# A change to a kernel

A Trainium2 kernel in raw Bass. Each change is traced through the code before it is run; then its result is given, and at the end why.

## The inputs

From the reference program:

~~~python
kernel_name = 'mk_adj_resnorm_d2_adj_r2_625ab3'
~~~

The reference program's inputs, by name, type and shape:

~~~text
x: float32 [8, 1024, 256]
adj: float32 [8, 1024, 1024]
L0_gnn_W1: float32 [512, 256]
L0_gnn_b1: float32 [512]
L0_gnn_gamma: float32 [512]
L0_gnn_beta: float32 [512]
L0_gnn_W2: float32 [256, 512]
L0_gnn_b2: float32 [256]
L1_gnn_W: float32 [256, 512]
~~~

## The kernel

This version passes the check below. Parts that the changes do not touch are left out, as marked.

~~~python
from contextlib import ExitStack
import concourse.bass as bass
from concourse import mybir
F32 = mybir.dt.float32
F32R = mybir.dt.float32r
BF16 = mybir.dt.bfloat16
ALU = mybir.AluOpType
ACT = mybir.ActivationFunctionType
P = 128
NORM_EPS = 1e-5
DEG_EPS = 1e-6
TINY = 1.1754944e-38
PRODUCT_BANKS = {
# ... lines 14 to 23 left out
SPLIT = 4096.0
ROUND_DOWN = 1.0 - 0.5 / SPLIT
TRANSPOSE_BANKS = (6, 7)
N_BANKS = 8
# ... lines 28 to 31 left out
H_SLOTS = 3
DN_LAG = 3
def graph_net(nc, x, adj, W1, b1, gamma, beta, W2, b2, WL, out):
    B, C, D = x.shape
    DH = W1.shape[0]
    NT = C // P
    ND = D // P
    NH = DH // P
    CH = 512
    NCH = C // CH
    assert NCH == 2 and NT == 8 and ND == 2 and NH == 4
    Q = 32
    NB = P // Q
    RB = C // NB
# ... lines 46 to 56 stand in the diff
    fills = [0] * N_BANKS
    turn = [0]
    def add_job(stage, tile):
        if stage in PRODUCT_BANKS:
            bank = PRODUCT_BANKS[stage][tile]
        else:
            bank = TRANSPOSE_BANKS[turn[0] % 2]
            turn[0] += 1
        bank_of[stage, tile] = bank
# ... lines 66 to 90 left out
    with ctx:
        at = [(nc.sbuf_base + 63) // 64 * 64]
        def place(name, shape, dt, offset=None):
            n = 4 if dt != BF16 else 2
            for d in shape[1:]:
                n *= d
            if offset is None:
                offset = at[0]
                at[0] += (n + 63) // 64 * 64
            return nc.alloc_sbuf_tensor_at(name, shape, dt, offset=offset), offset, offset + (n + 63) // 64 * 64
        raw, raw_at, _ = place("raw", [P, NT, C], F32)
        H, _, _ = place("H", [P, NT, C], F32R)
        adjT, _, _ = place("adjT", [P, NT, C], F32)
        HT, HT_at, _ = place("HT", [P, NT, C], F32R)
# ... lines 105 to 111 stand in the diff
        W1_high, _, _ = place("W1_high", [P, ND, DH], F32R)
        W1_low, _, _ = place("W1_low", [P, ND, DH], F32R)
        W1_cross, _, _ = place("W1_cross", [P, ND, DH], F32R)
        gW2T, _, _ = place("gW2T", [P, NH, D], F32)
        WLT, _, _ = place("WLT", [P, ND, 2 * D], F32)
        b1_row, _, _ = place("b1_row", [P, DH], F32)
        b2_row, _, _ = place("b2_row", [P, D], F32)
        bW2_row, _, _ = place("bW2_row", [P, D], F32)
        q_f32, q_at, _ = place("q_f32", [P, 2, D], F32)
        x1T, _, _ = place("x1T", [P, 2, ND, P], F32, q_at)
        ident, _, _ = place("ident", [P, P], F32)
        small, _, _ = place("small", [P, 20, NT], F32)
        z_high, _, nxt = place("z_high", [P, ND, C], F32R, raw_at)
        z_low, _, nxt = place("z_low", [P, ND, C], F32R, nxt)
        z_cross, _, nxt = place("z_cross", [P, ND, C], F32R, nxt)
        hrow, _, nxt = place("hrow", [P, H_SLOTS, DH], F32, nxt)
        assert nxt <= raw_at + 4 * NT * C
        xnT, _, _ = place("xnT", [P, 2, NH, P], F32, w_row_at)
        HB_TILE = NT // 2
        hbias, _, _ = place("hbias", [P, 2, DH], F32, x_lo_at + 4 * HB_TILE * D)
        adjB, _, _ = place("adjB", [P, NT, NB, RB], F32, raw_at)
        yv, _, nxt = place("yv", [P, NT, YP], F32, HT_at)
# ... lines 134 to 159 stand in the diff
        bank_full = [sem(f"bank_full{n}") for n in range(N_BANKS)]
        bank_empty = [sem(f"bank_empty{n}") for n in range(N_BANKS)]
        raw_loaded = [sem(f"raw_loaded{n}") for n in range(NT // 2)]
        adjB_loaded = [sem(f"adjB_loaded{n}") for n in range(NT)]
        adjT_ready, x_hi_half = (sem(n) for n in ("adjT_ready", "x_hi_half"))
        x_loaded, w_loaded, W2_loaded, W1_loaded, WL_loaded, rows_loaded, bias_loaded, table_loaded = (
            sem(n) for n in ("x_loaded", "w_loaded", "W2_loaded", "W1_loaded", "WL_loaded",
                              "rows_loaded", "bias_loaded",
                              "table_loaded"))
        ident_zero, ident_ready, eps_ready, ones_ready, x_split, x_hi_done, xb_part, xb_ready = (
            sem(n) for n in ("ident_zero", "ident_ready", "eps_ready", "ones_ready", "x_split", "x_hi_done",
                             "xb_part", "xb_ready"))
        q_hi_done, q_split, y_ones = (sem(n) for n in ("q_hi_done", "q_split", "y_ones"))
        H_ready, HT_ready, dn_ready, rDn_part, rDn_ready = (
            sem(n) for n in ("H_ready", "HT_ready", "dn_ready", "rDn_part", "rDn_ready"))
        be_done, rBe_ready, m_hi_done = (sem(n) for n in ("be_done", "rBe_ready", "m_hi_done"))
        relu_done = sem("relu_done")
        z_high_done, z_cross_done, hbias_done = (sem(n) for n in ("z_high_done", "z_cross_done", "hbias_done"))
        W1_high_done, W1_low_done, W1_low_scaled, W1_cross_done = (
# ... lines 179 to 192 stand in the diff
        def full(stage, tile, b):
            n = bank_of[stage, tile]
            return bank_full[n], b * fills[n] + (setup_fills[n] + nth[stage, tile] + 1)
        def emptied(stage, tile, b):
            n = bank_of[stage, tile]
            return bank_empty[n], b * fills[n] + (setup_empties[n] + nth[stage, tile] + 1)
        def free(stage, tile, b):
            n = bank_of[stage, tile]
            return bank_empty[n], b * fills[n] + (setup_empties[n] + nth[stage, tile])
        def fills_bank(ins, stage, tile):
            ins.then_inc(bank_full[bank_of[stage, tile]], 1)
        def empties_bank(ins, stage, tile):
            ins.then_inc(bank_empty[bank_of[stage, tile]], 1)
# ... lines 206 to 211 left out
        def _(sp):
            def load_raw(b, j):
                for a in range(NB):
                    sp.dma_start(raw[a * Q:(a + 1) * Q, 2 * j:2 * j + 2, :],
                                 adj[b, a * RB + 2 * j * Q:a * RB + (2 * j + 2) * Q, :]
                                 .rearrange("(t r) e -> r t e", r=Q)).then_inc(raw_loaded[j], 16)
# ... lines 218 to 221 left out
            def load_adjB(b, t):
                rows = adj[b, :, :].rearrange("(k t r) e -> t r k e", k=NB, t=NT)
                for a in range(NB):
                    sp.dma_start(adjB[a * Q:(a + 1) * Q, t, :, :], rows[t, :, :, a * RB:(a + 1) * RB])\
                      .then_inc(adjB_loaded[t], 16)
            def load_x(b):
                for a in range(NB):
                    sp.dma_start(x_in[a * Q:(a + 1) * Q, :, :],
# ... lines 230 to 245 stand in the diff
            sp.dma_start(b2_row[:, :], b2.partition_broadcast(P)).then_inc(bias_loaded, 16)
            def graph(b, more, first):
                if more:
                    sp.wait_ge(xb_ready, b * NT + NT)
                    sp.wait_ge(x_split, b * NT + NT)
                    load_x(b + 1)
                    sp.wait_ge(*full("Q", NT - 1, b))
# ... lines 253 to 256 left out
                    for t in range(NT):
                        sp.wait_ge(H_ready, (b + 1) * NT + t + 1)
                        sp.wait_ge(dn_ready, (b + 1) * NT + t + 1)
                        load_adjB(b + 1, t)
                for j in range(NT // 2):
                    sp.wait_ge(normed["o"], b * NT + 2 * j + 2)
                    if first:
                        sp.dma_start(out[b, 2 * j * P:(2 * j + 2) * P, :].rearrange("(t p) d -> p t d", p=P),
                                     xres[:, 2 * j:2 * j + 2, :]).then_inc(out_stored, 16)
                    else:
                        for a in range(NB):
                            sp.dma_start(out[b, a * RB + 2 * j * Q:a * RB + (2 * j + 2) * Q, :]
                                         .rearrange("(t r) d -> r t d", r=Q),
                                         xres[a * Q:(a + 1) * Q, 2 * j:2 * j + 2, :]).then_inc(out_stored, 16)
# ... lines 271 to 274 left out
            sp.wait_ge(out_stored, OUT_0 + OUT_B * (B - 1))
        @block.gpsimd
        def _(pool):
            nc.gpsimd.memset(ident[:, :], 0.0).then_inc(ident_zero, 1)
            nc.gpsimd.memset(x_hi[:, :, D:DP].bitcast(F32), 1.0).then_inc(ones_ready, 1)
            nc.gpsimd.memset(eps_c, NORM_EPS).then_inc(eps_ready, 1)
            pool.wait_ge(ident_zero, 1)
            nc.gpsimd.affine_select(out=ident[:, :], in_=ident[:, :], compare_op=ALU.not_equal, fill=1.0,
                                    base=0, pattern=[[-1, P]], channel_multiplier=1).then_inc(ident_ready, 1)
            def split_x(b):
                pool.wait_ge(x_hi_done, b + 1)
                for t in range(NT):
                    nc.gpsimd.tensor_tensor(x_lo[:, t, :], x_in[:, t, :], x_hi[:, t, 0:D].bitcast(F32), ALU.subtract)\
# ... lines 288 to 312 stand in the diff
                    nc.gpsimd.tensor_tensor(xres[:, t, :], x_in[:, t, :], x_in[:, t, :], ALU.add).then_inc(xb_part, 1)
                for t in range(NT):
                    pool.wait_ge(xb_part, b * NT + t + 1)
                    nc.gpsimd.tensor_tensor(xres[:, t, :], xres[:, t, :], b2_row[:, :], ALU.add).then_inc(xb_ready, 1)
            residual(0)
            def graph(b, more):
                def split_q(i):
                    pool.wait_ge(q_hi_done, b * NT + i + 1)
                    if i == HB_TILE:
                        pool.wait_ge(*emptied("P", NT - 1, b))
                    nc.gpsimd.tensor_tensor(x_lo[:, i, :], q_f32[:, i % 2, :], x_hi[:, i, 0:D].bitcast(F32),
                                            ALU.subtract).then_inc(q_split, 1)
                for s in range(NT + LAG_Q):
                    if s < NT:
                        pool.wait_ge(*emptied("M", s, b))
# ... lines 328 to 333 left out
                    split_x(b + 1)
                    pool.wait_ge(out_stored, b * OUT_B + OUT_0)
                    residual(b + 1)
# ... lines 337 to 342 stand in the diff
                act.wait_ge(x_loaded, b * IN_B + IN_0)
                nc.scalar.activation(x_hi[:, :, 0:D], x_in[:, :, :], ACT.Copy).then_inc(x_hi_done, 1)
            def split_first_x_hi():
                act.wait_ge(x_loaded, IN_0)
                nc.scalar.activation(x_hi[:, 0:NT // 2, 0:D], x_in[:, 0:NT // 2, :], ACT.Copy).then_inc(x_hi_half, 1)
                nc.scalar.activation(x_hi[:, NT // 2:NT, 0:D], x_in[:, NT // 2:NT, :], ACT.Copy)\
                  .then_inc(x_hi_done, 1)
            def take_weights(turn, targets):
# ... lines 351 to 377 stand in the diff
                nc.scalar.activation(m_hi[:, e, :], bank(stage, e)[:, 0:D], ACT.Identity, scale=rBe[:, e:e + 1])\
                  .then_inc(m_hi_done, 1)
            def root(norm, which, std, i, b):
                act.wait_ge(var_done[norm], b * NT + i + 1)
                nc.scalar.activation(std[:, i:i + 1], mv[:, which, i, 1:2], ACT.Sqrt, bias=eps_c)\
                  .then_inc(std_done[norm], 1)
            def take_adjT(c):
                for half in range(2):
                    tb = TRANSPOSE_BANKS[half]
                    act.wait_ge(bank_full[tb], adj_turn(c) + 1)
# ... lines 388 to 419 stand in the diff
                    act.wait_ge(dn_ready, b * NT + NT)
                    for d in range(ND):
                        act.wait_ge(*full("S2", ch * ND + d, b))
                        nc.scalar.activation(z_high[:, d, ch * CH:(ch + 1) * CH], bank("S2", ch * ND + d)[:, :], ACT.Copy,
                                             scale=ROUND_DOWN).then_inc(z_high_done, 1)
                def take_x_hi(i):
                    act.wait_ge(*emptied("Q", i, b))
                    nc.scalar.activation(x_hi[:, i, 0:D], q_f32[:, i % 2, :], ACT.Copy).then_inc(q_hi_done, 1)
                take_z_high(0)
                act.wait_ge(rDn_ready, b * 2 + 2)
                for s in range(NT + LAG_Q):
                    if s == max(SECOND_CHUNK):
                        take_z_high(1)
                    if s < NT:
                        act.wait_ge(*full("M", s, b))
                        empties_bank(nc.scalar.activation(hbias[:, s % 2, :], bank("M", s)[:, :], ACT.Identity,
# ... lines 436 to 448 stand in the diff
                          .then_inc(relu_done, 1)
                take_x_hi(NT - 1)
                for e in range(NT):
                    take_m_hi("S3", e, b, NT + e)
                if more:
                    split_x_hi(b + 1)
                def take_x1T(i):
                    act.wait_ge(*full("TX", i, b))
                    empties_bank(nc.scalar.activation(x1T[:, i % 2, :, :].rearrange("p k c -> p (k c)"),
                                                      bank("TX", i)[:, 0:D], ACT.Copy), "TX", i)
                for i in range(NT - 2):
                    root("1", 1, std_1, i, b)
                take_x1T(0)
                take_x1T(1)
                root("1", 1, std_1, NT - 2, b)
# ... lines 464 to 478 stand in the diff
                    for e in range(NT):
                        take_m_hi("S1", e, b + 1, e)
            over_graphs(act, graph)
        @block.vector
        def _(dve):
            def build_first_H(c):
                dve.wait_ge(raw_loaded[c // 2], IN_0)
                nc.vector.tensor_scalar(H[:, c, :], raw[:, c, :], 0.0, None, ALU.not_equal).then_inc(H_ready, 1)
# ... lines 487 to 491 left out
            def sum_Dn(c, b, into):
# ... lines 493 to 497 left out
                nc.vector.scalar_tensor_tensor(out=into[:, :], in0=raw[:, c, :], scalar=0.0, in1=w_row[:, :],
                                               op0=ALU.not_equal, op1=ALU.mult,
                                               accum_out=dn[:, c:c + 1]).then_inc(dn_ready, 1)
            def build_rDn(b):
# ... lines 502 to 507 left out
                nc.vector.tensor_tensor(rDn, dn_inv, dn_pos, ALU.mult).then_inc(rDn_part, 1)
                dve.wait_ge(rDn_part, b * 4 + 4)
                nc.vector.tensor_scalar(rDn_main, rDn, 1.0 + 1.0 / SPLIT, None, ALU.mult).then_inc(rDn_ready, 1)
                nc.vector.tensor_scalar(rDn_cross, rDn, -1.0 / SPLIT, None, ALU.mult).then_inc(rDn_ready, 1)
            def inverse_root(norm, std, rstd, i, b):
                dve.wait_ge(std_done[norm], b * NT + i + 1)
                nc.vector.reciprocal(rstd[:, i:i + 1], std[:, i:i + 1]).then_inc(rstd_done[norm], 1)
            def centre(norm, which, rows, rstd, i, b):
                dve.wait_ge(rstd_done[norm], b * NT + i + 1)
                nc.vector.tensor_scalar(rows, rows, mv[:, which, i, 0:1], rstd[:, i:i + 1],
                                        ALU.subtract, ALU.mult).then_inc(normed[norm], 1)
            def moments(norm, which, src, i, b):
                nc.vector.bn_stats(stats[:, i, :], src)
                dve.drain()
                nc.vector.bn_aggr(mv[:, which, i, :], stats[:, i, :]).then_inc(var_done[norm], 1)
# ... lines 523 to 527 left out
            def build_HT_columns(c):
                for tb in TRANSPOSE_BANKS:
                    dve.wait_ge(bank_empty[tb], adj_turn(c) + 1)
                nc.vector.tensor_scalar(HT[:, :, c * P:(c + 1) * P], adjT[:, :, c * P:(c + 1) * P], 0.0, None,
                                        ALU.not_equal).then_inc(HT_ready, 1)
            def transpose_blocks(t, b):
                dve.wait_ge(adjB_loaded[t], (b - 1) * (16 * NB) + 16 * NB)
                nc.vector.transpose(adjT[:, :, t * P:(t + 1) * P],
                                    adjB[:, t, :, :].rearrange("p k (j c) -> p j k c", c=Q)).then_inc(adjT_ready, 1)
# ... lines 537 to 554 stand in the diff
                  .then_inc(be_done, 1)
                dve.wait_ge(be_done, b * NT + e + 1)
                nc.vector.reciprocal(rBe[:, e:e + 1], be_safe[:, e:e + 1]).then_inc(rBe_ready, 1)
            def split_first_x_lo(tiles):
                for t in tiles:
                    nc.vector.tensor_tensor(x_lo[:, t, :], x_in[:, t, :], x_hi[:, t, 0:D].bitcast(F32), ALU.subtract)\
                      .then_inc(x_split, 1)
            dve.wait_ge(x_hi_half, 1)
            split_first_x_lo(range(NT // 2))
# ... lines 564 to 587 stand in the diff
            def graph(b, more):
                dve.wait_ge(bias_loaded, 16 * 2)
                dve.wait_ge(rDn_ready, b * 2 + 2)
                def take_z_low(ch):
                    for d in range(ND):
                        dve.wait_ge(z_high_done, b * (NCH * ND) + ch * ND + d + 1)
                        cols = slice(ch * CH, (ch + 1) * CH)
                        empties_bank(nc.vector.tensor_tensor(
                            z_low[:, d, cols], bank("S2", ch * ND + d)[:, :], z_high[:, d, cols].bitcast(F32),
                            ALU.subtract), "S2", ch * ND + d)
                def take_z_cross(ch):
                    for d in range(ND):
                        dve.wait_ge(*emptied("S2", ch * ND + d, b))
                        cols = slice(ch * CH, (ch + 1) * CH)
                        nc.vector.scalar_tensor_tensor(
                            out=z_cross[:, d, cols], in0=z_low[:, d, cols].bitcast(F32), scalar=-SPLIT,
                            in1=z_high[:, d, cols].bitcast(F32), op0=ALU.mult, op1=ALU.add).then_inc(z_cross_done, 1)
                def take_q(i):
# ... lines 606 to 615 stand in the diff
                    if s == max(SECOND_CHUNK):
                        take_z_low(1)
                    if s > LAG_Q:
                        take_q(s - LAG_Q - 1)
# ... lines 620 to 633 stand in the diff
                if more:
                    dve.wait_ge(q_split, b * NT + NT)
# ... lines 636 to 640 left out
                for i in range(NT + 1):
                    if i < NT:
                        dve.wait_ge(*full("S4", i, b))
# ... lines 644 to 664 stand in the diff
                        build_H_tile(c, b + 1)
                        if c >= NT - DN_LAG:
                            sum_Dn(c, b + 1, unread_V)
                    build_rDn(b + 1)
                for i in range(NT + 1):
                    if i < NT:
                        dve.wait_ge(*full("L", i, b))
                        nc.vector.tensor_scalar(deg_safe[:, i:i + 1], bank("L", i)[:, D:D + 1], DEG_EPS, None,
# ... lines 673 to 678 left out
                    if i > 0:
                        centre("o", 2, xres[:, i - 1, :], rstd_o, i - 1, b)
                    if i < NT:
                        dve.wait_ge(rdeg_done, b * NT + i + 1)
                        empties_bank(nc.vector.scalar_tensor_tensor(
# ... lines 684 to 690 stand in the diff
                        dve.wait_ge(sum_done, b * NT + i + 1)
                        moments("o", 2, xres[:, i, :], i, b)
# ... lines 693 to 704 left out
        def _(pe):
            mm = nc.tensor.matmul
            pe.wait_ge(ident_ready, 1)
            def transpose_weights(turn, fours):
                for tb, four in zip(TRANSPOSE_BANKS, fours):
                    if turn > 0:
                        pe.wait_ge(bank_empty[tb], turn)
# ... lines 712 to 720 stand in the diff
                    for part in range(parts):
                        lhsT, rhs = operands(k, i, part)
                        last = mm(bank(stage, i)[:, 0:n_cols], lhsT, rhs, start=(k == 0 and part == 0),
                                  stop=(k == NT - 1 and part == parts - 1))
                    if k == NT - 1:
                        fills_bank(last, stage, i)
# ... lines 727 to 740 left out
            def s1_step(e, c, b):
# ... lines 742 to 744 left out
                for n, args in enumerate((hi, lo) if c < NT - 1 else (lo, hi)):
                    last = mm(*args, start=(c == 0 and n == 0), stop=(c == NT - 1 and n == 1))
                if c == NT - 1:
                    fills_bank(last, "S1", e)
            def transpose_adj(c):
                for half, tb in enumerate(TRANSPOSE_BANKS):
                    pe.wait_ge(bank_empty[tb], adj_turn(c))
                    for k in range(4):
                        kt = half * 4 + k
                        last = nc.tensor.transpose(banks[tb][:, k * P:(k + 1) * P],
                                                   raw[:, c, kt * P:(kt + 1) * P], ident[:, :])
                    last.then_inc(bank_full[tb], 1)
            n_side = TRANSPOSE_BANKS[0]
            for c in range(NT):
                pe.wait_ge(H_ready, c + 1)
                pe.wait_ge(x_split, c + 1)
                for e in range(n_side):
# ... lines 762 to 787 stand in the diff
                        job = ch * ND + d
                        if k == 0:
                            pe.wait_ge(*free("S2", job, b))
                        for n, m in enumerate((m_hi, m_lo)):
                            last = mm(bank("S2", job)[:, :], m[:, k, d * P:(d + 1) * P],
# ... lines 793 to 796 left out
                for k in range(NT):
                    pe.wait_ge(HT_ready, b * NT + max(NT // NCH, k + 1))
                    pe.wait_ge(*emptied("S1", k, b))
                    s2_step(0, k)
                pe.wait_ge(HT_ready, b * NT + NT)
                for s in range(NT + LAG_Q):
                    for k in SECOND_CHUNK.get(s, ()):
                        s2_step(1, k)
                    if s < NT:
# ... lines 806 to 811 left out
                        for d in range(ND):
                            last = mm(bank("M", s)[:, :], z_cross[:, d, nodes], W1_cross[:, d, :],
                                      start=(d == 0), stop=(d == ND - 1))
                        fills_bank(last, "M", s)
                        pe.wait_ge(*free("P", s, b))
                        for d in range(ND):
                            mm(bank("P", s)[:, :], z_high[:, d, nodes], W1_high[:, d, :], start=(d == 0), stop=False)
                            last = mm(bank("P", s)[:, :], z_low[:, d, nodes], W1_low[:, d, :],
                                      start=False, stop=(d == ND - 1))
                        fills_bank(last, "P", s)
# ... lines 822 to 828 stand in the diff
                        fills_bank(last, "TH", i)
                    i = s - LAG_Q
                    if 0 <= i < NT:
                        pe.wait_ge(*free("Q", i, b))
                        pe.wait_ge(*emptied("TH", i, b))
                        for k in range(NH):
                            last = mm(bank("Q", i)[:, 0:D], xnT[:, i % 2, k, :], gW2T[:, k, :],
                                      start=(k == 0), stop=(k == NH - 1))
# ... lines 837 to 843 stand in the diff
                    fills_bank(last, "TX", i)
                tiled("S3", b, D, lambda c: pe.wait_ge(q_split, b * NT + c + 1), 2,
                      lambda c, e, part: (H_columns(c, e), (x_hi, x_lo)[part][:, c, 0:D]))
                tiled("S4", b, D, lambda e: pe.wait_ge(*emptied("S3", e, b)), 2,
                      lambda e, i, part: (HT[:, e, i * P:(i + 1) * P], (m_hi, m_lo)[part][:, e, :]),
                      before_last=lambda: (transpose_x1(0), transpose_x1(1)))
                for i in range(NT):
                    pe.wait_ge(*free("V", i, b))
                    pe.wait_ge(*emptied("TX", i, b))
                    for d in range(ND):
                        last = mm(bank("V", i)[:, :], x1T[:, i % 2, d, :], WLT[:, d, :],
# ... lines 855 to 859 left out
                tiled("L", b, D + 1, lambda j: pe.wait_ge(*emptied("V", j, b)), 1,
                      lambda j, i, part: (adjT[:, j, i * P:(i + 1) * P], yv[:, j, D:YP]))
                if more:
                    pe.wait_ge(x_split, (b + 1) * NT + NT)
                    for e in range(NT):
                        pe.wait_ge(*free("S1", e, b + 1))
# ... lines 866 to 871 left out
def kernel(**inputs):
# ... lines 873 to 878 left out
    for name in _INS:
        a = _np.ascontiguousarray(inputs[name])
        arrays[f"in_{name}_dram"] = a
        args.append(nc.dram_tensor(f"in_{name}_dram", a.shape, _mybir.dt.from_np(a.dtype), kind="ExternalInput").ap())
    shape = inputs['x'].shape
    args.append(nc.dram_tensor("out_0_dram", shape, _mybir.dt.from_np(_np.dtype('float32')),
# ... lines 885 to 888 left out
~~~

## The check

Each version is built for the chip and then run in the instruction-level simulator with its race detector on. The run must end, and the outputs must be finite and agree with the reference within bounds. A version can fail by a data race, a semaphore race, a deadlock, NaN or inf, wrong values, a read of memory that it has not written, or a refusal by the build. The simulator fills memory that was never written with NaN and refuses most reads of bytes that still belong to an earlier tile.

## Change 1, to the kernel above

~~~diff
--- before.py
+++ after.py
@@ -46,11 +46,13 @@
     assert RB == Q * NT
     DP = D + 2
     YP = 2 * D + 1
-    WL_TURN, W1_TURN, W2_TURN, BW2_TURN = 0, 2, 2 + NT, 3 + NT
+    W_FILLS = 3
+    W2_TURN, W1_TURN, WL_TURN = 0, 2, 4
+    BW2_BANK = 5
     def adj_turn(c):
-        return 1 if c == 0 else 2 + c
-    setup_fills = [0, 0, 0, 0, 0, 0, 4 + NT, 3 + NT]
-    setup_empties = [1, 1, 1, 1, 1, 1, 4 + NT, 3 + NT]
+        return c + min(c + 1, W_FILLS)
+    setup_fills = [0, 0, 0, 0, 0, 1, W_FILLS + NT, W_FILLS + NT]
+    setup_empties = [1, 1, 1, 1, 1, 1, W_FILLS + NT, W_FILLS + NT]
     IN_0, IN_B = 16, 16 * NB
     OUT_0, OUT_B = 16 * (NT // 2), 16 * NB * (NT // 2)
     bank_of, nth = {}, {}
@@ -105,7 +107,7 @@
         x_hi, _, _ = place("x_hi", [P, NT, DP], F32R)
         x_lo, x_lo_at, _ = place("x_lo", [P, NT, D], F32R)
         m_hi, m_hi_at, _ = place("m_hi", [P, NT, D], F32R)
-        m_lo, m_lo_at, _ = place("m_lo", [P, NT, D], F32R)
+        m_lo, _, _ = place("m_lo", [P, NT, D], F32R)
         x_in, _, _ = place("x_in", [P, NT, D], F32)
         xres, xres_at, _ = place("xres", [P, NT, D], F32)
         w_row, w_row_at, _ = place("w_row", [P, C], F32)
@@ -134,26 +136,20 @@
         o_f32, _, nxt = place("o_f32", [P, 2, D], F32, nxt)
         unread_V, _, _ = place("unread_V", [P, C], F32, nxt)
         unread, _, _ = place("unread", [P, C], BF16, q_at)
-        W1n, _, nxt = place("W1n", [P, NH, D], F32, m_lo_at)
-        W1T_0, _, nxt = place("W1T_0", [P, DH], F32, nxt)
-        W2n_0, _, _ = place("W2n_0", [P, DH], F32, nxt)
-        WLn, _, nxt = place("WLn", [P, ND, 2 * D], F32, m_hi_at)
-        W1T_1, _, nxt = place("W1T_1", [P, DH], F32, nxt)
-        W2n_1, _, _ = place("W2n_1", [P, DH], F32, nxt)
-        W1T, W2n = (W1T_0, W1T_1), (W2n_0, W2n_1)
-        gamma_row, _, nxt = place("gamma_row", [P, DH], F32, xres_at)
-        beta_row, _, nxt = place("beta_row", [P, DH], F32, nxt)
-        W2b, _, nxt = place("W2b", [P, DH], F32, nxt)
-        bW2_wide, _, _ = place("bW2_wide", [P, ND, P], F32, nxt)
+        W1n, _, nxt = place("W1n", [P, NH, D], F32, m_hi_at)
+        W2n, _, nxt = place("W2n", [P, ND, DH], F32, nxt)
+        WLn, _, nxt = place("WLn", [P, ND, 2 * D], F32, nxt)
+        W2T, _, _ = place("W2T", [P, NH, D], F32, nxt)
+        beta_wide, _, _ = place("beta_wide", [P, NH, P], F32, HT_at)
+        W1T, _, _ = place("W1T", [P, ND, DH], F32, xres_at)
         def col(n):
             return small[:, n, :]
         (dn, dn_pos, dn_safe, dn_inv, rDn, be_safe, rBe, deg_safe, rdeg, std_h, rstd_h, std_1, rstd_1,
-         std_o, rstd_o, neg_mean_1, rDn_main, rDn_cross) = (col(n) for n in (*range(16), 18, 19))
-        eps_c, bW2_c, gW2_sum, gW2_off = (
-            small[:, 16, 0:1], small[:, 16, 1:1 + ND], small[:, 16, 1 + ND:1 + 2 * ND], small[:, 17, 1:1 + ND])
+         std_o, rstd_o, gb, rDn_main, rDn_cross) = (col(n) for n in (*range(16), 18, 19))
+        gamma_c, beta_c, eps_c = gb[:, 0:NH], gb[:, NH:2 * NH], small[:, 16, 0:1]
         stats, _, _ = place("stats", [P, NT, 6], F32)
         mv, _, _ = place("mv", [P, 3, NT, 2], F32)
-        assert at[0] <= nc.sbuf_usable_end, (at[0], nc.sbuf_usable_end)
+        assert NT >= 2 * NH and at[0] <= nc.sbuf_usable_end, (at[0], nc.sbuf_usable_end)
         banks = [ctx.enter_context(nc.psum_tensor(f"bank{n}", [P, 512], F32)) for n in range(N_BANKS)]
         def sem(name):
             return ctx.enter_context(nc.semaphore(name))
@@ -179,14 +175,12 @@
             sem(n) for n in ("W1_high_done", "W1_low_done", "W1_low_scaled", "W1_cross_done"))
         deg_done, rdeg_done, o_done, sum_done = (sem(n) for n in ("deg_done", "rdeg_done", "o_done", "sum_done"))
         norms = ("h", "1", "o")
-        neg_mean_done = sem("neg_mean_done")
         stats_done = sem("stats_done")
         var_done = {n: sem(f"var_done_{n}") for n in norms}
         std_done = {n: sem(f"std_done_{n}") for n in norms}
         rstd_done = {n: sem(f"rstd_done_{n}") for n in norms}
-        normed = {n: sem(f"normed_{n}") for n in ("1", "o")}
-        WL_centred, W2_product, W2_sum, W2_off, W2_centred, bW2_wide_done = (
-            sem(n) for n in ("WL_centred", "W2_product", "W2_sum", "W2_off", "W2_centred", "bW2_wide_done"))
+        normed = {n: sem(f"normed_{n}") for n in norms}
+        W2T_scaled, beta_wide_done = sem("W2T_scaled"), sem("beta_wide_done")
         out_stored = sem("out_stored")
         def bank(stage, tile):
             return banks[bank_of[stage, tile]]
@@ -230,16 +224,13 @@
                                  x[b, a * RB:(a + 1) * RB, :].rearrange("(t r) d -> r t d", r=Q)).then_inc(x_loaded, 16)
             def load_w(b):
                 sp.dma_start(w_row[:, :], adj[b, 0, :].partition_broadcast(P)).then_inc(w_loaded, 16)
-            sp.dma_start(WLn[:, :, :], WL.rearrange("(t p) d -> p t d", p=P)).then_inc(WL_loaded, 16)
+            sp.dma_start(W2n[:, :, :], W2.rearrange("(t p) d -> p t d", p=P)).then_inc(W2_loaded, 16)
             sp.dma_start(x_in[:, :, :], x[0, :, :].rearrange("(t p) d -> p t d", p=P)).then_inc(x_loaded, 16)
             load_first_rows(0)
             sp.dma_start(W1n[:, :, :], W1.rearrange("(t p) d -> p t d", p=P)).then_inc(W1_loaded, 16)
+            sp.dma_start(WLn[:, :, :], WL.rearrange("(t p) d -> p t d", p=P)).then_inc(WL_loaded, 16)
             load_first_rows(1)
             load_first_rows(2)
-            for o in range(ND):
-                sp.dma_start(W2n[o][:, :], W2[o * P:(o + 1) * P, :]).then_inc(W2_loaded, 16)
-            sp.dma_start(beta_row[:, :], beta.partition_broadcast(P)).then_inc(rows_loaded, 16)
-            sp.dma_start(gamma_row[:, :], gamma.partition_broadcast(P)).then_inc(rows_loaded, 16)
             load_w(0)
             load_first_rows(3)
             sp.dma_start(b1_row[:, :], b1.partition_broadcast(P)).then_inc(bias_loaded, 16)
@@ -288,25 +279,15 @@
                       .then_inc(x_split, 1)
             for d in range(ND):
                 pool.wait_ge(W1_high_done, d + 1)
-                nc.gpsimd.tensor_tensor(W1_low[:, d, :], W1T[d][:, :], W1_high[:, d, :].bitcast(F32), ALU.subtract)\
+                nc.gpsimd.tensor_tensor(W1_low[:, d, :], W1T[:, d, :], W1_high[:, d, :].bitcast(F32), ALU.subtract)\
                   .then_inc(W1_low_done, 1)
             for d in range(ND):
                 pool.wait_ge(W1_low_scaled, d + 1)
                 nc.gpsimd.tensor_tensor(W1_cross[:, d, :], W1_high[:, d, :].bitcast(F32),
                                         W1_low[:, d, :].bitcast(F32), ALU.subtract).then_inc(W1_cross_done, 1)
-            pool.wait_ge(W2_loaded, 16 * ND)
-            pool.wait_ge(rows_loaded, 16 * 2)
-            for o in range(ND):
-                if o > 0:
-                    pool.wait_ge(W2_sum, o)
-                nc.gpsimd.tensor_tensor(W2b[:, :], W2n[o][:, :], beta_row[:, :], ALU.mult).then_inc(W2_product, 1)
-            for o in range(ND):
-                pool.wait_ge(W2_product, o + 1)
-                nc.gpsimd.tensor_tensor(W2n[o][:, :], W2n[o][:, :], gamma_row[:, :], ALU.mult).then_inc(W2_product, 1)
             pool.wait_ge(x_loaded, IN_0)
             pool.wait_ge(bias_loaded, 16 * 2)
-            pool.wait_ge(bW2_wide_done, ND)
-            pool.wait_ge(bank_full[TRANSPOSE_BANKS[0]], BW2_TURN + 1)
+            pool.wait_ge(W1_low_done, ND)
             pool.wait_ge(HT_ready, NT)
             def residual(b):
                 for t in range(NT):
@@ -337,6 +318,10 @@
             over_graphs(pool, graph)
         @block.scalar
         def _(act):
+            act.dma_start(beta_c, beta.rearrange("(k p) -> p k", p=P), allow_slow_non_contiguous=True)\
+               .then_inc(rows_loaded, 16)
+            act.dma_start(gamma_c, gamma.rearrange("(k p) -> p k", p=P), allow_slow_non_contiguous=True)\
+               .then_inc(rows_loaded, 16)
             act.wait_ge(eps_ready, 1)
             nc.scalar.activation(small[:, 17, 0:1], eps_c, ACT.Sqrt).then_inc(table_loaded, 1)
             def split_x_hi(b):
@@ -351,27 +336,8 @@
                 for tb, target in zip(TRANSPOSE_BANKS, targets):
                     act.wait_ge(bank_full[tb], turn + 1)
                     nc.scalar.activation(target, banks[tb][:, :], ACT.Copy).then_inc(bank_empty[tb], 1)
-            def sum_W2_beta():
-                for o in range(ND):
-                    act.wait_ge(W2_product, o + 1)
-                    nc.scalar.activation(W2b[:, :], W2b[:, :], ACT.Copy, accum_out=bW2_c[:, o:o + 1]).then_inc(W2_sum, 1)
-            def centre_W2():
-                for o in range(ND):
-                    act.wait_ge(W2_product, ND + o + 1)
-                    nc.scalar.activation(W2n[o][:, :], W2n[o][:, :], ACT.Copy, accum_out=gW2_sum[:, o:o + 1])\
-                      .then_inc(W2_sum, 1)
-                act.wait_ge(W2_sum, 2 * ND)
-                nc.scalar.activation(gW2_off, gW2_sum, ACT.Copy, scale=-1.0 / DH).then_inc(W2_off, 1)
-                act.wait_ge(W2_off, 1)
-                for o in range(ND):
-                    nc.scalar.activation(W2n[o][:, :], W2n[o][:, :], ACT.Identity, bias=gW2_off[:, o:o + 1])\
-                      .then_inc(W2_centred, 1)
-                act.wait_ge(ident_ready, 1)
-                for o in range(ND):
-                    nc.scalar.activation(bW2_wide[:, o, :], ident[:, :], ACT.Identity, scale=0.0,
-                                         bias=bW2_c[:, o:o + 1]).then_inc(bW2_wide_done, 1)
+            take_weights(W2_TURN, [W2T[:, 2 * k:2 * k + 2, :].rearrange("p k o -> p (k o)") for k in range(NH // 2)])
             split_first_x_hi()
-            take_weights(WL_TURN, [WLT[:, d, :] for d in range(ND)])
             def take_m_hi(stage, e, b, n):
                 act.wait_ge(*full(stage, e, b))
                 act.wait_ge(rBe_ready, b * NT + (e + 1 if stage == "S1" else NT))
@@ -388,32 +354,25 @@
                     nc.scalar.activation(adjT[:, half * 4:half * 4 + 4, c * P:(c + 1) * P],
                                          banks[tb][:, :].rearrange("p (k c) -> p k c", c=P), ACT.Copy)\
                       .then_inc(bank_empty[tb], 1)
-            for c in range(NT):
+            for c in range(NT - 1):
                 take_adjT(c)
                 if c == 0:
-                    take_weights(W1_TURN, [W1T[d][:, :] for d in range(ND)])
-                if c == 1:
+                    take_weights(W1_TURN, [W1T[:, d, :] for d in range(ND)])
                     for d in range(ND):
-                        nc.scalar.activation(W1_high[:, d, :], W1T[d][:, :], ACT.Copy, scale=ROUND_DOWN)\
+                        nc.scalar.activation(W1_high[:, d, :], W1T[:, d, :], ACT.Copy, scale=ROUND_DOWN)\
                           .then_inc(W1_high_done, 1)
-                if c == 3:
+                if c == 4:
                     for d in range(ND):
                         act.wait_ge(W1_low_done, d + 1)
                         nc.scalar.activation(W1_low[:, d, :], W1_low[:, d, :].bitcast(F32), ACT.Copy, scale=SPLIT)\
                           .then_inc(W1_low_scaled, 1)
-                if c == 5:
-                    sum_W2_beta()
-                if c == 6:
-                    centre_W2()
+                if c == 1:
+                    take_weights(WL_TURN, [WLT[:, d, :] for d in range(ND)])
             take_m_hi("S1", 0, 0, 0)
             take_m_hi("S1", 1, 0, 1)
-            take_weights(W2_TURN, [gW2T[:, 2 * k:2 * k + 2, :].rearrange("p k o -> p (k o)") for k in range(NH // 2)])
-            for e in range(2, NT - 1):
+            take_adjT(NT - 1)
+            for e in range(2, NT):
                 take_m_hi("S1", e, 0, e)
-            act.wait_ge(bank_full[TRANSPOSE_BANKS[0]], BW2_TURN + 1)
-            nc.scalar.activation(bW2_row[:, :], banks[TRANSPOSE_BANKS[0]][:, 0:D], ACT.Copy)\
-              .then_inc(bank_empty[TRANSPOSE_BANKS[0]], 1)
-            take_m_hi("S1", NT - 1, 0, NT - 1)
             def graph(b, more):
                 def take_z_high(ch):
                     act.wait_ge(HT_ready, b * NT + NT)
@@ -436,13 +395,13 @@
                                                           scale=rDn_cross[:, s:s + 1]), "M", s)
                     if s > LAG_Q:
                         take_x_hi(s - LAG_Q - 1)
-                    if 0 <= s - 1 < NT:
-                        root("h", 0, std_h, s - 1, b)
                     if 0 <= s - LAG_T < NT:
                         i = s - LAG_T
                         act.wait_ge(*full("TH", i, b))
                         empties_bank(nc.scalar.activation(xnT[:, i % 2, :, :].rearrange("p k c -> p (k c)"),
                                                           bank("TH", i)[:, :], ACT.Copy), "TH", i)
+                    if 0 <= s - 1 < NT:
+                        root("h", 0, std_h, s - 1, b)
                     if s < NT:
                         act.wait_ge(*emptied("P", s, b))
                         nc.scalar.activation(hrow[:, s % H_SLOTS, :], hrow[:, s % H_SLOTS, :], ACT.Relu)\
@@ -464,15 +423,9 @@
                 root("1", 1, std_1, NT - 1, b)
                 for i in range(NT):
                     act.wait_ge(*full("V", i, b))
-                    act.wait_ge(rstd_done["1"], b * NT + i + 1)
-                    empties_bank(nc.scalar.activation(yv[:, i, 0:2 * D], bank("V", i)[:, :], ACT.Identity,
-                                                      scale=rstd_1[:, i:i + 1]), "V", i)
+                    empties_bank(nc.scalar.activation(yv[:, i, 0:2 * D], bank("V", i)[:, :], ACT.Copy), "V", i)
                     if i + 2 < NT:
                         take_x1T(i + 2)
-                act.wait_ge(neg_mean_done, b + 1)
-                for i in range(NT):
-                    nc.scalar.activation(xres[:, i, :], xres[:, i, :], ACT.Identity, scale=rstd_1[:, i:i + 1],
-                                         bias=neg_mean_1[:, i:i + 1]).then_inc(normed["1"], 1)
                 for i in range(NT):
                     root("o", 2, std_o, i, b)
                 if more:
@@ -537,18 +490,18 @@
             def build_HT_rows(k, b):
                 dve.wait_ge(adjT_ready, (b - 1) * NT + NT)
                 nc.vector.tensor_scalar(HT[:, k, :], adjT[:, k, :], 0.0, None, ALU.not_equal).then_inc(HT_ready, 1)
-            for n in range(TRANSPOSE_BANKS[0]):
+            for n in range(BW2_BANK):
                 nc.vector.memset(banks[n][:, 0:1], 0.0).then_inc(bank_empty[n], 1)
-            halves = [WLn[:, o, side * D:(side + 1) * D] for o in range(ND) for side in range(2)]
-            dve.wait_ge(WL_loaded, 16)
-            for n, half in enumerate(halves):
-                nc.vector.bn_stats(stats[:, n, :], half)
-            dve.drain()
-            for n, half in enumerate(halves):
-                nc.vector.bn_aggr(mv[:, 0, n, :], stats[:, n, :])
-            dve.drain()
-            for n, half in enumerate(halves):
-                nc.vector.tensor_scalar(half, half, mv[:, 0, n, 0:1], None, ALU.subtract).then_inc(WL_centred, 1)
+            dve.wait_ge(rows_loaded, 16 * 2)
+            for k in range(NH):
+                nc.vector.tensor_copy(beta_wide[:, k, :], beta_c[:, k:k + 1].to_broadcast([P, P]))\
+                  .then_inc(beta_wide_done, 1)
+            def scale_W2T():
+                for n in range(NH // 2):
+                    dve.wait_ge(bank_empty[TRANSPOSE_BANKS[n]], W2_TURN + 1)
+                    for k in (2 * n, 2 * n + 1):
+                        nc.vector.tensor_scalar(gW2T[:, k, :], W2T[:, k, :], gamma_c[:, k:k + 1], None, ALU.mult)\
+                          .then_inc(W2T_scaled, 1)
             def take_rBe(e, b):
                 dve.wait_ge(*full("S1", e, b))
                 nc.vector.tensor_scalar(be_safe[:, e:e + 1], bank("S1", e)[:, D:D + 1], 1.0, None, ALU.max)\
@@ -564,24 +517,27 @@
             build_first_H(0)
             dve.wait_ge(x_hi_done, 1)
             split_first_x_lo(range(NT // 2, NT))
+            dve.wait_ge(bank_full[BW2_BANK], 1)
+            nc.vector.tensor_copy(bW2_row[:, :], banks[BW2_BANK][:, 0:D]).then_inc(bank_empty[BW2_BANK], 1)
             build_first_H(1)
-            build_first_H(2)
+            scale_W2T()
             for c in range(2, NT):
-                if c + 1 < NT:
-                    build_first_H(c + 1)
+                build_first_H(c)
                 build_HT_columns(c - 2)
                 if c >= NT // 2:
                     sum_Dn(c - NT // 2, 0, unread)
+            build_HT_columns(NT - 2)
             n_side = TRANSPOSE_BANKS[0]
             take_rBe(0, 0)
+            dve.wait_ge(bank_full[TRANSPOSE_BANKS[1]], adj_turn(NT - 1) + 1)
             for e in range(NT):
+                if e == 2:
+                    build_HT_columns(NT - 1)
                 if e + 1 < n_side:
                     take_rBe(e + 1, 0)
                 take_m_lo("S1", e, 0, e)
                 if n_side <= e + 1 < NT:
                     take_rBe(e + 1, 0)
-                if e < 2:
-                    build_HT_columns(NT - 2 + e)
             for c in range(NT // 2, NT):
                 sum_Dn(c, 0, unread)
             build_rDn(0)
@@ -606,10 +562,8 @@
                     dve.wait_ge(*full("Q", i, b))
                     if i >= 2:
                         dve.wait_ge(q_split, b * NT + i - 1)
-                    dve.wait_ge(rstd_done["h"], b * NT + i + 1)
-                    empties_bank(nc.vector.scalar_tensor_tensor(
-                        out=q_f32[:, i % 2, :], in0=bank("Q", i)[:, 0:D], scalar=rstd_h[:, i:i + 1],
-                        in1=bW2_row[:, :], op0=ALU.mult, op1=ALU.add), "Q", i)
+                    empties_bank(nc.vector.tensor_tensor(q_f32[:, i % 2, :], bank("Q", i)[:, 0:D],
+                                                         bW2_row[:, :], ALU.add), "Q", i)
                 take_z_low(0)
                 take_z_cross(0)
                 for s in range(NT + LAG_Q):
@@ -620,14 +574,15 @@
                     if 0 <= s - 1 < NT:
                         dve.wait_ge(relu_done, b * NT + s)
                         moments("h", 0, hrow[:, (s - 1) % H_SLOTS, :], s - 1, b)
-                    if 0 <= s - 2 < NT:
-                        inverse_root("h", std_h, rstd_h, s - 2, b)
                     if s < NT:
                         dve.wait_ge(*full("P", s, b))
                         dve.wait_ge(hbias_done, b * NT + s + 1)
                         empties_bank(nc.vector.scalar_tensor_tensor(
                             out=hrow[:, s % H_SLOTS, :], in0=bank("P", s)[:, :], scalar=rDn_main[:, s:s + 1],
                             in1=hbias[:, s % 2, :], op0=ALU.mult, op1=ALU.add), "P", s)
+                    if 0 <= s - 1 < NT:
+                        inverse_root("h", std_h, rstd_h, s - 1, b)
+                        centre("h", 0, hrow[:, (s - 1) % H_SLOTS, :], rstd_h, s - 1, b)
                     if s == max(SECOND_CHUNK):
                         take_z_cross(1)
                 take_q(NT - 1)
@@ -644,21 +599,19 @@
                         empties_bank(nc.vector.scalar_tensor_tensor(
                             out=xres[:, i, :], in0=bank("S4", i)[:, 0:D], scalar=rDn[:, i:i + 1],
                             in1=xres[:, i, :], op0=ALU.mult, op1=ALU.add), "S4", i)
+                    if i > 0:
+                        inverse_root("1", std_1, rstd_1, i - 1, b)
                     if i < NT:
                         dve.wait_ge(*emptied("S4", i, b))
                         nc.vector.bn_stats(stats[:, i, :], xres[:, i, :]).then_inc(stats_done, 1)
                     if i > 0:
                         if i < NT:
                             dve.wait_ge(stats_done, b * NT + i + 1)
-                        inverse_root("1", std_1, rstd_1, i - 1, b)
+                        centre("1", 1, xres[:, i - 1, :], rstd_1, i - 1, b)
                     if i < NT:
                         if i == 0:
                             dve.drain()
                         nc.vector.bn_aggr(mv[:, 1, i, :], stats[:, i, :]).then_inc(var_done["1"], 1)
-                dve.wait_ge(var_done["1"], b * NT + NT)
-                dve.wait_ge(rstd_done["1"], b * NT + NT)
-                nc.vector.scalar_tensor_tensor(out=neg_mean_1, in0=mv[:, 1, :, 0], scalar=-1.0, in1=rstd_1,
-                                               op0=ALU.mult, op1=ALU.mult).then_inc(neg_mean_done, 1)
                 nc.vector.memset(yv[:, :, 2 * D:YP], 1.0).then_inc(y_ones, 1)
                 if more:
                     for c in range(NT):
@@ -684,7 +637,6 @@
                             out=o_f32[:, i % 2, :], in0=bank("L", i)[:, 0:D], scalar=rdeg[:, i:i + 1],
                             in1=yv[:, i, 0:D], op0=ALU.mult, op1=ALU.add), "L", i)
                         dve.wait_ge(*emptied("L", i, b))
-                        dve.wait_ge(normed["1"], b * NT + i + 1)
                         nc.vector.scalar_tensor_tensor(out=xres[:, i, :], in0=o_f32[:, i % 2, :], scalar=0.0,
                                                        in1=xres[:, i, :], op0=ALU.max, op1=ALU.add)\
                           .then_inc(sum_done, 1)
@@ -712,9 +664,16 @@
                     for j, src in enumerate(four):
                         last = nc.tensor.transpose(banks[tb][:, j * P:(j + 1) * P], src, ident[:, :])
                     last.then_inc(bank_full[tb], 1)
-            pe.wait_ge(WL_centred, 2 * ND)
-            transpose_weights(WL_TURN, [[WLn[:, o, (side * ND + d) * P:(side * ND + d + 1) * P]
-                                         for side in range(2) for o in range(ND)] for d in range(ND)])
+            pe.wait_ge(W2_loaded, 16)
+            transpose_weights(W2_TURN, [[W2n[:, o, k * P:(k + 1) * P] for k in (2 * n, 2 * n + 1) for o in range(ND)]
+                                        for n in range(NH // 2)])
+            pe.wait_ge(beta_wide_done, NH)
+            for tb in TRANSPOSE_BANKS:
+                pe.wait_ge(bank_empty[tb], W2_TURN + 1)
+            for k in range(NH):
+                last = mm(banks[BW2_BANK][:, 0:D], beta_wide[:, k, :], W2T[:, k, :],
+                          start=(k == 0), stop=(k == NH - 1))
+            last.then_inc(bank_full[BW2_BANK], 1)
             pe.wait_ge(ones_ready, 1)
             def tiled(stage, b, n_cols, ready, parts, operands, before_last=None):
                 def one(i, k):
@@ -762,26 +721,19 @@
                     if c == 0:
                         pe.wait_ge(*free("S1", e, 0))
                     s1_step(e, c, 0)
-                if c == 1:
+                transpose_adj(c)
+                if c == 0:
                     pe.wait_ge(W1_loaded, 16)
                     transpose_weights(W1_TURN, [[W1n[:, h, d * P:(d + 1) * P] for h in range(NH)] for d in range(ND)])
-                else:
-                    transpose_adj(max(c - 1, 0))
-            transpose_adj(NT - 1)
+                if c == 1:
+                    pe.wait_ge(WL_loaded, 16)
+                    transpose_weights(WL_TURN, [[WLn[:, o, (side * ND + d) * P:(side * ND + d + 1) * P]
+                                                 for side in range(2) for o in range(ND)] for d in range(ND)])
             for e in range(n_side, NT):
                 pe.wait_ge(*free("S1", e, 0))
                 for c in range(NT):
                     s1_step(e, c, 0)
-                if e == n_side:
-                    pe.wait_ge(W2_centred, ND)
-                    transpose_weights(W2_TURN, [[W2n[o][:, k * P:(k + 1) * P] for k in (2 * n, 2 * n + 1)
-                                                 for o in range(ND)] for n in range(NH // 2)])
-            pe.wait_ge(bank_empty[TRANSPOSE_BANKS[0]], BW2_TURN)
-            pe.wait_ge(bW2_wide_done, ND)
-            for o in range(ND):
-                last = mm(banks[TRANSPOSE_BANKS[0]][:, o * P:(o + 1) * P], bW2_wide[:, o, :], ident[:, :],
-                          start=True, stop=True)
-            last.then_inc(bank_full[TRANSPOSE_BANKS[0]], 1)
+            pe.wait_ge(W2T_scaled, NH)
             def graph(b, more):
                 def s2_step(ch, k):
                     for d in range(ND):
@@ -822,7 +774,7 @@
                     i = s - LAG_T
                     if 0 <= i < NT:
                         pe.wait_ge(*free("TH", i, b))
-                        pe.wait_ge(relu_done, b * NT + i + 1)
+                        pe.wait_ge(normed["h"], b * NT + i + 1)
                         for k in range(NH):
                             last = nc.tensor.transpose(bank("TH", i)[:, k * P:(k + 1) * P],
                                                        hrow[:, i % H_SLOTS, k * P:(k + 1) * P], ident[:, :])
@@ -837,7 +789,7 @@
                         fills_bank(last, "Q", i)
                 def transpose_x1(i):
                     pe.wait_ge(*free("TX", i, b))
-                    pe.wait_ge(*emptied("S4", i, b))
+                    pe.wait_ge(normed["1"], b * NT + i + 1)
                     for d in range(ND):
                         last = nc.tensor.transpose(bank("TX", i)[:, d * P:(d + 1) * P],
                                                    xres[:, i, d * P:(d + 1) * P], ident[:, :])
~~~

### Trace

1. Hunks in order.
   - Turn constants: W2 0, W1 2, WL 4, new `adj_turn`, and bank 5 gets one setup fill.
   - Placement: W1n, W2n, WLn, W2T from `m_hi_at`; `beta_wide` at `HT_at`; W1T at `xres_at`; `gb` in column 15.
   - Semaphores: `normed["h"]`, `W2T_scaled`, `beta_wide_done` replace the centring ones.
   - SP: load order. Pool: the W2 products go, and the residual gate becomes `W1_low_done`.
   - ACT: two small DMAs, W2T taken first, `W1_high` moved to c == 0, root after TH, yv unscaled.
   - DVE: beta_wide, scale_W2T, bW2 copy, HT order, and centring of hrow and xres.
   - PE: W2 transposes, bW2 matmul into bank 5, adj order, waits on `normed`.

2. Do the turns on banks 6 and 7 tile exactly? `adj_turn(c) = c + min(c+1, 3)` gives 1, 3, 5, 6, 7, 8, 9, 10. With 0, 2 and 4 for weights that is 0..10, so 11 fills, equal to `W_FILLS + NT`. PE issues W2, adj0, W1, adj1, WL, adj2..adj7. ACT empties W2, adj0, W1, adj1, WL, adj2..adj6, m_hi 0 and 1, then adj7. Both orders agree.

3. Bank 5. The memset loop covers banks 0..4, and the sixth empty comes from DVE's `bW2_row` copy after `bank_full[BW2_BANK] >= 1`. PE at c = 0, e = 5 needs `bank_empty[5] >= 1` if that tile sits there. PE's bW2 matmul needs `beta_wide_done >= 4` and both transpose banks at 1. ACT takes W2T before the x_hi halves, so nothing circles. The DVE reaches the copy after x_lo, which needs ACT, and after `build_first_H(0)`, which needs SP's first load of raw.

4. Overlay sizes. W1n is 4*256*4 = 4096 bytes, and W2n, WLn and W2T are each 4096: 16384 in all, equal to m_hi plus m_lo at 8192 each. m_hi tile 0 is written after `full("S1", 0)`, a matmul issued after the W1, W2 and WL transposes on PE, whose matmuls complete in program order. m_lo tiles 4..7 cover W2T, whose readers are the PE bW2 matmul (ordered through `bank_full[5]`) and DVE itself earlier. Both close.

5. `beta_wide` at `HT_at`, 2048 bytes. The first HT write is `build_HT_columns(0)`, after DVE waited on `bank_full[5]`, raised by the last matmul reading beta_wide. It closes.

6. `gb` is `small[:, 15, :]`, eight columns, with NH = 4 for gamma and 4 for beta. Index 15 is taken by nothing else in the tuple, and eps_c is index 16. DVE waits `rows_loaded >= 32` for both DMAs before its first read of either.

7. Arithmetic of bW2. Row m of the product is the sum over k, p of beta[k*128+p] * W2T[p,k,o], which is beta times W2 transposed. The W2T slots run k outer, o inner, matching `"p k o -> p (k o)"`. gamma multiplies per partition. Normalised rows then pass through xnT, so dropping the scale in take_q is consistent. Norm 1 is now applied in place before TX and before the final sum, so unscaled yv is consistent as well.

8. W1T. Who writes and who reads? On ACT at c = 0:
   `take_weights(W1_TURN, [W1T[:, d, :] for d in range(ND)])` is two activations, each waiting `bank_full[tb] >= 3` and incrementing `bank_empty[tb]`.
   Directly after it come the two activations `W1_high[:, d, :] <- W1T[:, d, :]`. The queue holds: write W1T[0], write W1T[1], read W1T[0], read W1T[1]. Is there a wait on `bank_empty[6]` or `[7]` reaching 3, or any other event that implies the writes completed? None is printed. The body of take_weights is fully shown, and the loop over d holds only the activation. `bank_full >= 3` is raised by PE and covers only ACT's earlier adj0 copies.

9. Was this ordered before? The old code read W1T at c == 1, after `take_adjT(1)`, which waited `bank_full[tb] >= 4`. PE raises that only after its `bank_empty[tb] >= 3` wait, and ACT's W1 copies bring it to 3. So a semaphore chain closed it. Moving the reads into the c == 0 branch cuts the chain.

10. Does queue order on ACT suffice? The Trainium skill's VectorE page says a same-engine read after write needs a semaphore, and names a ScalarE accumulator output read stale by the next op. One intervening DVE op removed the staleness in those trials, and here one activation stands between each pair. That is a measurement on DVE, not an ordering. The kernel orders such pairs itself at the same distance: `take_z_cross` waits `emptied("S2", ...)` for DVE's own z_low two instructions back, and `residual` waits `xb_part`. The W1T pair is therefore unordered.

11. Later W1T accesses. Pool reads W1T after `W1_high_done`. That increment is on ACT activations issued after both W1T writes, so it covers them too. Pool's residual waits on `W1_low_done >= ND`, so xres overwrites come after its reads.

12. WLT and gW2T. ACT's WLT copies reach PE through `bank_empty >= 5` before adj2. gW2T reaches PE through `W2T_scaled >= 4`. scale_W2T reads W2T after `bank_empty[6+n] >= 1`. All close.

13. HT order. DVE at e = 2 waits `bank_empty >= 11` for column block 7. ACT needs m_hi 0 and 1, hence rBe 0 and 1, and DVE gives both before e = 2. No cycle.

14. The h loop. ACT now does TH(s - LAG_T) before root(s - 1). With a lag of 1, TH(s-1) would need normed s, hence that very root, and would hang. With a lag of 2 it needs root(s-2), done the trip before. The LAG_T value is left out. hrow has three slots: P(s) overwrites slot s-3, and TH(s-3) at trip s-1 precedes P(s) on PE for a lag of 2, which fits `H_SLOTS = 3`. No hang is shown.

15. Norm 1. PE's `transpose_x1(1)` needs normed 2, from DVE trip i = 2, needing S4 tile 2 and ACT root(1), which comes before take_x1T(0). Root(6) comes after take_x1T(1), which is needed by DVE trip 7 only. The interior of `tiled` is partly left out, but no cycle appears. The removed `normed["1"]` wait before the final sum is covered through TX, V and L on PE.

16. Weighing. Counts, overlays and values hold. The one fault found is the ACT read of W1T right after ACT's own write, with the former chain gone. It exists on every schedule. Second, much weaker, is a hang should LAG_T be 1. The forecast is a data race on W1T, reported by the detector.

Verdict before the run: it fails with a data race (chance of passing: 30 in 100).

### Result

The version failed with a data race.

~~~text
RaceCondition: Single-core race (core 0)
READ(W1T_88) without proper synchronization with prior op WRITE(W1T_88) which is Activation instruction #10, but this READ is only synchronized with Activation instructions through #9.
Prior Instruction I-823 : ACT Activation wait:S[bank_full6]>=3 out=[dt.float32@W1T_88_set:[[1024, 128], [1, 512]]] in=[dt.float32@bank6_set:[[512, 128], [1, 512]], 0, 1, 0] func=ActivationFunctionType.Copy  update:S[bank_empty6]++1
Current Instruction I-826 : ACT Activation out=[dt.float32r@W1_high_60_set:[[1024, 128], [1, 512]]] in=[dt.float32@W1T_88_set:[[1024, 128], [1, 512]], 0, 0.9998779296875, 0] func=ActivationFunctionType.Copy  update:S[W1_high_done]++1
~~~

## Trying a fix

Steps 8 to 10 found this. I-823 is the W1T[0] copy out of bank6, Activation #10, at `bank_full6` >= 3. I-826 is the `W1_high` read of it, ordered only through #9. Here each read is to wait for its own bank's `bank_empty` at W1_TURN + 1 = 3, d = 1 included.

~~~diff
--- before.py
+++ after.py
@@ -360,4 +360,5 @@
                     take_weights(W1_TURN, [W1T[:, d, :] for d in range(ND)])
                     for d in range(ND):
+                        act.wait_ge(bank_empty[TRANSPOSE_BANKS[d]], W1_TURN + 1)
                         nc.scalar.activation(W1_high[:, d, :], W1T[:, d, :], ACT.Copy, scale=ROUND_DOWN)\
                           .then_inc(W1_high_done, 1)
~~~

W2T, adj0 and W1 empty each transpose bank once, so 3 is reached only when the W1T copy completes. Those copies precede the wait in the ACT queue and need nothing after it, so no deadlock arises. `W1_high_done` still covers Pool's W1T reads. No count or space changes. The remaining risk is a fault hidden so far, chiefly a hang in the h loop if the left-out LAG_T is 1; a value of 2 is likely. Chance of passing: 87 in 100.

The patched version passed the check.

The run confirms the patch: the race is gone and no hang or further fault appeared. The patched version was not run on a chip. The two waits cure the fault, since each `W1_high` read now waits for its own half's copy. They keep the whole change.

## Why change 1 failed

The rule comes from the message: a read on the engine that wrote the data needs synchronization with that write. Before the change, the `bank_full` of 4 in `take_adjT(1)` followed PE's wait for a `bank_empty` of 3. The VectorE page supports the rule, but one intervening DVE op removed the staleness measured there. Here one activation intervenes on ACT, so harm on a chip is unclear and not run.

The trace in hindsight. The verdict was right. Step 8 decided it, and step 9 correctly found the lost chain through `bank_empty` of 3. Step 8's remark that `bank_full >= 3` covers only the adj0 copies matches the message's #9.

Step 10 is wrong in one example. It says the kernel orders pairs "at the same distance" and cites `residual`. There the write of tile t and its second add are NT = 8 instructions apart, not two. The `take_z_cross` example does hold, two instructions back.

Step 14 rested on the left-out `LAG_T`, and step 15 on left-out parts of `tiled`. The patched version keeps that loop and ends, so the left-out `LAG_T` is not 1, the value at which step 14 rightly foresees a hang.

To carry over. When a read moves earlier on the engine that wrote the data, find the semaphore wait or explicit drain that proved the write complete at the old place, and check that some wait or explicit drain before the new place still proves it, directly or through another engine.
